# A change to a kernel

A Trainium2 kernel in Tile for eight cores. Each change is traced through the code before it is run; then its result is given, and at the end why.

## The inputs

From the reference program:

~~~python
kernel_name = 'mk_prb_d1_jaxref_r8_713634'
_drawn_inputs = setup_float32
def setup_float32(seed: int=0):
    np.random.seed(seed)
    _w = jnp.asarray
    def _L0_attn_setup():
        import math
        import jax, jax.numpy as jnp
        import numpy as np
        D_MODEL = 128
        N_HEADS = 16
        HEAD_DIM = D_MODEL // N_HEADS
        def build_rope_cache(seq_len, head_dim):
            half = head_dim // 2
            inv_freq = 1.0 / 10000.0 ** (jnp.arange(half, dtype=jnp.float32) / half)
            pos = jnp.arange(seq_len, dtype=jnp.float32)
            angles = jnp.outer(pos, inv_freq)
            return (jnp.cos(angles)[None, None], jnp.sin(angles)[None, None])
        def apply_rope(x, cos, sin):
            half = x.shape[-1] // 2
            x1, x2 = (x[..., :half], x[..., half:])
            return jnp.concatenate((x1 * cos - x2 * sin, x1 * sin + x2 * cos), axis=-1)
        key = jax.random.key(0)
        ks = jax.random.split(key, 5)
        B, S = (2, 256)
        bound = 1.0 / math.sqrt(D_MODEL)
        x = jax.random.normal(ks[0], (B, S, D_MODEL), dtype=jnp.float32)
        qkv_w = jax.random.uniform(ks[1], (3 * D_MODEL, D_MODEL), minval=-bound, maxval=bound, dtype=jnp.float32)
        qkv_b = jax.random.uniform(ks[2], (3 * D_MODEL,), minval=-bound, maxval=bound, dtype=jnp.float32)
        out_w = jax.random.uniform(ks[3], (D_MODEL, D_MODEL), minval=-bound, maxval=bound, dtype=jnp.float32)
        out_b = jax.random.uniform(ks[4], (D_MODEL,), minval=-bound, maxval=bound, dtype=jnp.float32)
        return {'x': x, 'qkv_w': qkv_w, 'qkv_b': qkv_b, 'out_w': out_w, 'out_b': out_b}
    _L0_attn_in = _L0_attn_setup()
    def _L0_ffn_setup():
        import jax, jax.numpy as jnp
        import numpy as np
        TOP_K = 2
        key = jax.random.key(0)
        ks = jax.random.split(key, 6)
        B, S, D, F, E = (2, 256, 128, 512, 8)
        sd = 1.0 / np.sqrt(D)
        sf = 1.0 / np.sqrt(F)
        return {'x': jax.random.normal(ks[0], (B, S, D), jnp.float32), 'gate_w': jax.random.normal(ks[1], (D, E), jnp.float32) * sd, 'w1': jax.random.normal(ks[2], (E, D, F), jnp.float32) * sd, 'b1': jax.random.normal(ks[3], (E, F), jnp.float32) * 0.01, 'w2': jax.random.normal(ks[4], (E, F, D), jnp.float32) * sf, 'b2': jax.random.normal(ks[5], (E, D), jnp.float32) * 0.01}
    _L0_ffn_in = _L0_ffn_setup()
    _d = {'L0_attn_x': _L0_attn_in['x'], 'L0_attn_qkv_w': _L0_attn_in['qkv_w'], 'L0_attn_qkv_b': _L0_attn_in['qkv_b'], 'L0_attn_out_w': _L0_attn_in['out_w'], 'L0_attn_out_b': _L0_attn_in['out_b'], 'L0_ffn_gate_w': _L0_ffn_in['gate_w'], 'L0_ffn_w1': _L0_ffn_in['w1'], 'L0_ffn_b1': _L0_ffn_in['b1'], 'L0_ffn_w2': _L0_ffn_in['w2'], 'L0_ffn_b2': _L0_ffn_in['b2']}
    _x0 = _d['L0_attn_x']
    _d['L0_attn_x'] = jax.random.normal(jax.random.fold_in(jax.random.key(0), 1), (8, 512, 128), dtype=_x0.dtype)
    del _x0
    return _d
def setup_float32(seed=0):
    import zlib
    import numpy as np
    out = dict(_drawn_inputs(seed))
    spreads = {}
    factors = {'L0_ffn_b1': 8.0, 'L0_ffn_b2': 8.0}
    for name, (base, spread) in spreads.items():
        noise = np.random.default_rng([zlib.crc32(name.encode()), seed]).standard_normal(out[name].shape)
        drawn = base * np.exp(spread * noise) if base else spread * noise
        out[name] = jnp.asarray(drawn.astype(out[name].dtype))
    for name, factor in factors.items():
        out[name] = (out[name] * factor).astype(out[name].dtype)
    return out
def setup_inputs():
    return {k: jnp.asarray(v).astype(jnp.bfloat16) for k, v in setup_float32(0).items()}
~~~

## The kernel

This version passes the check below.

~~~python
import numpy as np
import ml_dtypes
from contextlib import ExitStack
from concourse import bass, mybir
from concourse.libnrt import PhysicalAddress, logical_to_physical_core_id
from concourse.replica_groups import get_dma_mask_from_physical
BF = mybir.dt.bfloat16
F32 = mybir.dt.float32
U32 = mybir.dt.uint32
ACT = mybir.ActivationFunctionType
ALU = mybir.AluOpType
ENG = mybir.EngineType
S, D, H, HD = 512, 128, 16, 8
E, F = 8, 512
NT = S // 128
CAP = 56
SAFE = 64.0
BIG = 3.0e38
A_ID, A_CS, A_END = 0, 256, 768
B_TRI, B_HM, B_I8, B_IS, B_CS, B_END = 0, 128, 640, 648, 1160, 1672
def input_shard_spec():
    return {"L0_attn_x": (("core_a", "core_b", "hbm"), None, None)}
def _tables():
    half = HD // 2
    inv = (1.0 / 10000.0 ** (np.arange(half, dtype=np.float32) / half)).astype(np.float32)
    ang = np.outer(np.arange(S, dtype=np.float32), inv)
    cs = np.zeros((128, 2, S), np.float32)
    for p in range(128):
        cs[p, 0] = np.cos(ang[:, p % 4])
        cs[p, 1] = np.sin(ang[:, p % 4]) * (-1.0 if p % 8 < 4 else 1.0)
    a = np.zeros((128, A_END), np.float32)
    a[:, 0:128] = np.eye(128)
    for p in range(128):
        a[p ^ 4, 128 + p] = 1.0
    a[:, A_CS:] = cs[:, :, 0:256].reshape(128, 512)
    b = np.zeros((128, B_END), np.float32)
    k = np.arange(128)[:, None]
    q = np.arange(128)[None, :]
    b[:, B_TRI : B_TRI + 128] = k <= q
    for p in range(128):
        j = (p % 32) // 8
        b[p, B_HM + j * 128 : B_HM + (j + 1) * 128] = 1.0
    b[:, B_I8 : B_I8 + 8] = np.arange(8)
    s = np.arange(1, 65)
    b[:, B_IS : B_IS + 512] = np.repeat(np.where(s <= CAP, s, -1), 8)
    b[:, B_CS:] = cs[:, :, 256:512].reshape(128, 512)
    return a.astype(ml_dtypes.bfloat16), b.astype(ml_dtypes.bfloat16)
def _head_blocks():
    p = np.arange(128)
    return (p[:, None] // HD == p[None, :] // HD).astype(ml_dtypes.bfloat16)
def _phys(logical, node):
    return PhysicalAddress.from_phys(logical_to_physical_core_id(logical, node), node_id=node)
def _to_rank0(arm):
    dst = _phys(arm.logical - arm.logical % 8, arm.node_id_4)
    return dict(
        pid=dst.pnc,
        routing_id=dst.rid,
        dma_engine_mask=get_dma_mask_from_physical(arm.pa.phys, dst.phys),
    )
def kernel(tc, ins, outs):
    nc = tc.nc
    x_d = ins["L0_attn_x"]
    qkvw_d, qkvb_d = ins["L0_attn_qkv_w"], ins["L0_attn_qkv_b"]
    ow_d, ob_d = ins["L0_attn_out_w"], ins["L0_attn_out_b"]
    gw_d = ins["L0_ffn_gate_w"]
    w1_d, b1_d, w2_d, b2_d = ins["L0_ffn_w1"], ins["L0_ffn_b1"], ins["L0_ffn_w2"], ins["L0_ffn_b2"]
    out = outs[0]
    a_np, b_np = _tables()
    a_d = nc.inline_tensor(a_np, name="ctab_a")
    b_d = nc.inline_tensor(b_np, name="ctab_b")
    blk_d = nc.inline_tensor(_head_blocks(), name="cblk")
    z_d = nc.inline_tensor(np.zeros((1, E * F), ml_dtypes.bfloat16), name="czero")
    with ExitStack() as es:
        P = es.enter_context(tc.sbuf_pool(name="per", bufs=1))
        W = es.enter_context(tc.sbuf_pool(name="work", bufs=3))
        PS = es.enter_context(tc.psum_pool(name="ps", bufs=3))
        PM = es.enter_context(tc.psum_pool(name="pm", bufs=2))
        def psS(shape=(128, 2, 512), dt=F32):
            return PS.tile(list(shape), dt, name="psS", tag="psS")
        def psM(shape, dt=F32):
            return PM.tile(shape, dt, name="psM", tag="psM")
        mm = nc.tensor.matmul
        V = nc.vector
        PO = nc.gpsimd
        x_sb = P.tile([128, NT, D], BF, name="x_sb")
        xr = x_d[0, :, :].rearrange("(c p) d -> p c d", p=128)
        ta = P.tile([128, A_END], BF, name="ta")
        tb = P.tile([128, B_END], BF, name="tb")
        wq_sb = P.tile([128, 2, D], BF, name="wq_sb")
        wvo_sb = P.tile([128, 2, D], BF, name="wvo_sb")
        gw_sb = P.tile([128, E], BF, name="gw_sb")
        w1_sb = P.tile([128, E, F], BF, name="w1_sb")
        w2_sb = P.tile([128, E, 4, D], BF, name="w2_sb")
        bq = P.tile([128, D], BF, name="bq")
        wl = P.tile([128, E, F], BF, name="wl")
        w1m = P.tile([128, E, F], BF, name="w1m")
        bo = P.tile([128, D], BF, name="bo")
        warm = P.tile([128, 512], BF, name="warm")
        blk = P.tile([128, 128], BF, name="blk")
        es.enter_context(tc.manual_schedule(engines={ENG.PE, ENG.Activation, ENG.DVE, ENG.SP, ENG.Pool}))
        nc.scalar.preload_act_table_set("natural_log_exp_and_others")
        V.memset(bq[:], 0.0)
        V.memset(warm[:], 0.0)
        nc.sync.dma_start(out=x_sb[:, 0:2, :], in_=xr[:, 0:2, :])
        nc.scalar.dma_start(out=ta[:], in_=a_d[:])
        nc.sync.dma_start(out=wq_sb[:], in_=qkvw_d[0:256, :].rearrange("(t p) d -> p t d", p=128))
        PO.dma_start(out=x_sb[:, 2:4, :], in_=xr[:, 2:4, :])
        nc.sync.dma_start(out=bq[0:6:2, :], in_=qkvb_d[:].rearrange("(t d) -> t d", t=3))
        bsrc = qkvb_d[:].rearrange("(t h f i) -> t h f i", t=3, f=2, i=4)
        bdst = bq[1:5:2, :].rearrange("p (h f i) -> p h f i", f=2, i=4)
        nc.scalar.dma_start(out=bdst[:, :, 0, :], in_=bsrc[0:2, :, 1, :])
        nc.scalar.dma_start(out=bdst[:, :, 1, :], in_=bsrc[0:2, :, 0, :])
        PO.dma_start(out=gw_sb[:], in_=gw_d[:, :])
        nc.sync.dma_start(out=tb[:], in_=b_d[:])
        nc.sync.dma_start(out=wvo_sb[:, 0, :], in_=qkvw_d[256:384, :])
        nc.sync.dma_start(out=wvo_sb[:, 1, :], in_=ow_d[:, :])
        eps = P.tile([128, 1], F32, name="eps")
        V.memset(eps[:], 1e-5)
        V.memset(bo[:], 0.0)
        ones_mat = P.tile([128, 128], BF, name="ones_mat")
        V.memset(ones_mat[:], 1.0)
        vp = P.tile([128, NT, H, 9], BF, name="vp")
        PO.memset(vp[:], 1.0)
        PO.dma_start(out=blk[:], in_=blk_d[:])
        PO.dma_start(out=bo[0:8, :], in_=b2_d[:, :])
        PO.dma_start(out=bo[8:9, :], in_=ob_d[:].unsqueeze(0))
        gatep = P.tile([128, NT, 128], BF, name="gatep")
        PO.memset(gatep[:], 0.0)
        PO.memset(gatep[:, :, 8:9], 1.0)
        nc.sync.dma_start(out=w1_sb[0:127, :, :], in_=w1_d[:, 0:127, :].rearrange("e d f -> d e f"))
        nc.sync.dma_start(out=w1_sb[127:128, :, :], in_=b1_d[:, :].unsqueeze(0))
        nc.sync.dma_start(out=wl[127:128, :, :].rearrange("p e f -> p (e f)"), in_=z_d[:])
        nc.sync.dma_start(out=wl[0:127, :, :], in_=w1_d[:, 127, :].unsqueeze(0).broadcast_to([127, E, F]))
        nc.sync.dma_start(out=w2_sb[:], in_=w2_d[:, :, :].rearrange("e (c f) d -> f e c d", f=128))
        ident = ta[:, 0:128]
        idperm = ta[:, 0:256]
        csA = ta[:, A_CS:A_END].rearrange("p (s n) -> p s n", s=2)
        csB = tb[:, B_CS:B_END].rearrange("p (s n) -> p s n", s=2)
        tri = tb[:, B_TRI : B_TRI + 128]
        hmask = tb[:, B_HM : B_HM + 512].rearrange("p (j n) -> p j n", j=4)
        iota8 = tb[:, B_I8 : B_I8 + 8]
        iotas = tb[:, B_IS : B_IS + 512].rearrange("p (s e) -> p s e", e=8)
        pwarm = psM([128, 512])
        for _ in range(6):
            mm(pwarm[:], lhsT=warm[:, 0:128], rhs=warm[:], start=True, stop=True)
        st6 = P.tile([128, NT, 6], F32, name="st6")
        mv = P.tile([128, NT, 2], F32, name="mv")
        lnv = P.tile([128, NT], F32, name="lnv")
        rstd = P.tile([128, NT], F32, name="rstd")
        xn = P.tile([128, NT, D], BF, name="xn")
        xnT = P.tile([128, S], BF, name="xnT")
        xT = P.tile([128, S], BF, name="xT")
        wqk = P.tile([128, 2, 2, 128], BF, name="wqk")
        wvo = P.tile([128, 2, 128], BF, name="wvo")
        wvT, woT = wvo[:, 0, :], wvo[:, 1, :]
        def stats(c0):
            for c in (c0, c0 + 1):
                V.bn_stats(st6[:, c, :], x_sb[:, c, :])
            for c in (c0, c0 + 1):
                V.bn_aggr(mv[:, c, :], st6[:, c, :])
        def rst(c0):
            nc.scalar.activation(lnv[:, c0 : c0 + 2], mv[:, c0 : c0 + 2, 1], ACT.Ln, bias=eps[:])
            nc.scalar.activation(rstd[:, c0 : c0 + 2], lnv[:, c0 : c0 + 2], ACT.Exp, scale=-0.5)
        def norm(c0):
            for c in (c0, c0 + 1):
                V.tensor_scalar(
                    xn[:, c, :], x_sb[:, c, :], mv[:, c, 0:1], rstd[:, c : c + 1], op0=ALU.subtract, op1=ALU.mult
                )
        def trans(c0, src, dst, copy):
            px = psM([128, 2, 128], BF)
            for c in range(2):
                nc.tensor.transpose(px[:, c, :], src[:, c0 + c, :], ident)
            copy(dst[:, c0 * 128 : c0 * 128 + 256], px[:].rearrange("p c t -> p (c t)"))
        rot = P.tile([128, 2, S], BF, name="rot")
        qm = P.tile([128, 4, S], BF, name="qm")
        kT = rot[:, 1, :]
        def qk_bias(ts, pq4=None):
            if pq4 is None:
                pq4 = psS()[:].rearrange("p t (s n) -> p t s n", s=2)
            for t in ts:
                mm(
                    pq4[:, t, :, :],
                    lhsT=bq[:],
                    rhs=ident[:, 2 * t : 2 * t + 2].unsqueeze(2).broadcast_to([128, 2, 256]),
                    start=True,
                    stop=False,
                    skip_group_check=True,
                )
            return pq4
        def qk(c0, pq4):
            n0 = c0 * 128
            for t in range(2):
                for s in range(2):
                    mm(
                        pq4[:, t, s, :],
                        lhsT=wqk[:, t, s, :],
                        rhs=xnT[:, n0 : n0 + 256],
                        start=False,
                        stop=(s == 1),
                        skip_group_check=True,
                    )
            return pq4
        def rope_mul(c0, pq4, lo, n):
            c = csA if c0 == 0 else csB
            tt = W.tile([128, 2, 2, n], BF, name="tt")
            V.tensor_tensor(
                tt[:],
                pq4[:, :, :, lo : lo + n],
                c[:, :, lo : lo + n].unsqueeze(1).broadcast_to([128, 2, 2, n]),
                op=ALU.mult,
            )
            return tt
        def rope_add(c0, tt, lo, n, mid=lambda: None):
            o = c0 * 128 + lo
            V.tensor_tensor(rot[:, :, o : o + n], tt[:, :, 0, :], tt[:, :, 1, :], op=ALU.add)
            mid()
            V.tensor_tensor(
                qm[:, :, o : o + n],
                rot[:, 0, o : o + n].unsqueeze(1).broadcast_to([128, 4, n]),
                hmask,
                op=ALU.mult,
            )
        def rope(c0, pq4, lo, n):
            rope_add(c0, rope_mul(c0, pq4, lo, n), lo, n)
        def vproj(c0):
            pv = psM([128, 2, 128])
            for c in range(2):
                n0 = (c0 + c) * 128
                mm(pv[:, c, :], lhsT=xnT[:, n0 : n0 + 128], rhs=wvT, start=True, stop=False)
                mm(pv[:, c, :], lhsT=ident[:, 4:5].broadcast_to([128, 128]), rhs=bq[:], start=False, stop=True)
            return pv
        def vcopy(c0, pv):
            V.tensor_copy(vp[:, c0 : c0 + 2, :, 0:8], pv[:].rearrange("p c (h d) -> p c h d", d=8))
        scale = 1.0 / float(np.sqrt(HD))
        aT = P.tile([128, NT, 128], BF, name="aT")
        po_of = {}
        pend = []
        def keep_warm(o, first):
            mm(o, lhsT=warm[:, 0:128], rhs=warm[:, 0 : o.shape[-1]], start=first, stop=first, skip_group_check=True)
        def score_mm(qb, kb, gp):
            ps = psS()
            for gi in range(2):
                g = gp * 2 + gi
                mm(
                    ps[:, gi, :].rearrange("p (j q) -> p j q", j=4),
                    lhsT=kT[32 * g : 32 * g + 32, kb * 128 : (kb + 1) * 128],
                    rhs=qm[32 * g : 32 * g + 32, :, qb * 128 : (qb + 1) * 128],
                    start=True,
                    stop=True,
                )
            return ps
        def expo(qb, kb, gp, ps):
            pT = W.tile([128, 8, 128], BF, name="pT", bufs=8)
            nc.scalar.activation(pT[:], ps[:].rearrange("p g (j q) -> p (g j) q", j=4), ACT.Exp, scale=scale)
            if kb == qb:
                PO.affine_select(
                    pT[:],
                    pT[:],
                    pattern=[[0, 8], [1, 128]],
                    base=0,
                    channel_multiplier=-1,
                    compare_op=ALU.is_ge,
                    fill=0.0,
                )
            pend.append((qb, kb, gp, pT))
        def score(qb, kb, gp):
            expo(qb, kb, gp, score_mm(qb, kb, gp))
        def score2(qb, kb):
            pss = [score_mm(qb, kb, gp) for gp in range(2)]
            for gp in range(2):
                expo(qb, kb, gp, pss[gp])
        def av(n=1, dummies=0):
            for _ in range(n):
                qb, kb, gp, pT = pend.pop(0)
                if qb not in po_of:
                    bank = psM([128, 512])
                    po_of[qb] = [bank[:, 0 : H * 9].rearrange("p (h d) -> p h d", d=9), 0, bank]
                po, done, bank = po_of[qb]
                total = (qb + 1) * 2
                for hh in range(8):
                    mm(
                        po[:, gp * 8 + hh, :],
                        lhsT=pT[:, hh, :],
                        rhs=vp[:, kb, gp * 8 + hh, :],
                        start=(done == 0 and hh == 0),
                        stop=(done == total - 1 and hh == 7),
                        skip_group_check=True,
                    )
                po_of[qb][1] += 1
                for _ in range(dummies):
                    keep_warm(bank[:, 144:512], False)
        def finish(qb):
            po = po_of[qb][0]
            rec = W.tile([128, H], F32, name="rec")
            V.reciprocal(rec[:], po[:, :, 8])
            at = W.tile([128, H, 8], BF, name="at")
            V.tensor_tensor(at[:], po[:, :, 0:8], rec[:].unsqueeze(2).broadcast_to([128, H, 8]), op=ALU.mult)
            return at
        def finish_t(qb, at):
            pat = psM([128, 128], BF)
            nc.tensor.transpose(pat[:], at[:].rearrange("p h d -> p (h d)"), ident)
            V.tensor_copy(aT[:, qb, :], pat[:])
        rs = P.tile([128, 2], BF, name="rs")
        chk = P.tile([1, 4], F32, name="chk")
        flag = P.tile([1, 2], mybir.dt.int32, name="flag")
        limit = (SAFE / ((D + 1) * scale)) ** 2
        def gram():
            pg = psM([128, 2, 128])
            for t in range(2):
                mm(pg[:, t, :], lhsT=wqk[:, t, 0, :], rhs=wqk[:, t, 0, :], start=True, stop=False)
                mm(pg[:, t, :], lhsT=bq[:], rhs=bq[:], start=False, stop=True)
            return pg
        def gram_bound(pg):
            gm = W.tile([128, 2, 128], F32, name="gm", bufs=1)
            V.tensor_tensor(gm[:], pg[:], blk[:].unsqueeze(1).broadcast_to([128, 2, 128]), op=ALU.mult)
            yield
            with nc.allow_low_precision(reason="a bound with a wide margin"):
                V.tensor_reduce(rs[:], gm[:], axis=mybir.AxisListType.X, op=ALU.add, apply_absolute_value=True)
        def check_mm(sel):
            pc = psM([1, 2 * 128 + NT * 8])
            for t in range(2):
                mm(pc[:, t * 128 : (t + 1) * 128], lhsT=rs[:, t : t + 1], rhs=ident, start=True, stop=True)
            mm(pc[:, 256:], lhsT=ones_mat[:, 0:1], rhs=sel[:].rearrange("p c e -> p (c e)"), start=True, stop=True)
            V.tensor_reduce(
                chk[:, 0:2], pc[:, 0:256].rearrange("p (t n) -> p t n", t=2), axis=mybir.AxisListType.X, op=ALU.max
            )
            V.tensor_reduce(chk[:, 2:3], pc[:, 256:], axis=mybir.AxisListType.X, op=ALU.max)
            V.tensor_tensor(chk[:, 3:4], chk[:, 0:1], chk[:, 1:2], op=ALU.mult)
            V.tensor_scalar(flag[:, 1:2], chk[:, 3:4], limit, None, op0=ALU.is_gt)
            V.scalar_tensor_tensor(
                flag[:, 0:1], chk[:, 2:3], CAP + 0.5, flag[:, 1:2], op0=ALU.is_gt, op1=ALU.max
            )
        stats(0)
        rst(0)
        pw = psS()
        trans(0, x_sb, xT, nc.scalar.copy)
        for t in range(2):
            mm(pw[:, 0, t * 256 : (t + 1) * 256], lhsT=wq_sb[:, t, :], rhs=idperm, start=True, stop=True)
        norm(0)
        nc.scalar.copy(wqk[:].rearrange("p t s d -> p (t s d)"), pw[:, 0, :])
        pqA = qk_bias((0,))
        trans(0, xn, xnT, V.tensor_copy)
        qk_bias((1,), pqA)
        stats(2)
        qk(0, pqA)
        rst(2)
        rope(0, pqA, 0, 128)
        for t in range(2):
            mm(pw[:, 1, t * 128 : (t + 1) * 128], lhsT=wvo_sb[:, t, :], rhs=ident, start=True, stop=True)
        nc.scalar.copy(wvo[:].rearrange("p t d -> p (t d)"), pw[:, 1, 0:256])
        trans(2, x_sb, xT, nc.scalar.copy)
        psg = psM([128, 512])
        psg8 = psg[:, 0 : (NT + 1) * 8].rearrange("p (c e) -> p c e", e=8)
        keep_warm(psg[:, 64:512], True)
        keep_warm(psg[:, 64:512], True)
        score2(0, 0)
        norm(2)
        ropeA = rope_mul(0, pqA, 128, 128)
        trans(2, xn, xnT, V.tensor_copy)
        for c in range(NT):
            mm(psg8[:, c, :], lhsT=xT[:, c * 128 : (c + 1) * 128], rhs=gw_sb[:], start=True, stop=True)
        mm(psg8[:, NT, :], lhsT=ones_mat[:], rhs=gw_sb[:], start=True, stop=True)
        lg = P.tile([128, NT, 8], F32, name="lg")
        sgw = P.tile([128, 8], F32, name="sgw")
        rope_add(0, ropeA, 128, 128, lambda: V.tensor_copy(sgw[:], psg8[:, NT, :]))
        pqB = qk_bias((0, 1))
        pvA = vproj(0)
        score2(1, 1)
        qk(2, pqB)
        V.tensor_tensor(
            lg[:],
            sgw[:].unsqueeze(1).broadcast_to([128, NT, 8]),
            mv[:, :, 0:1].broadcast_to([128, NT, 8]),
            op=ALU.mult,
        )
        vcopy(0, pvA)
        V.tensor_tensor(lg[:], psg8[:, 0:NT, :], lg[:], op=ALU.subtract)
        m8 = P.tile([128, NT, 8], F32, name="m8")
        i8 = P.tile([128, NT, 8], U32, name="i8")
        for c in range(NT):
            V.max(m8[:, c, :], lg[:, c, :])
        for c in range(NT):
            V.max_index(i8[:, c, :], m8[:, c, :], lg[:, c, :])
        ropeB0 = rope_mul(2, pqB, 0, 128)
        ropeB1 = rope_mul(2, pqB, 128, 128)
        PO.memset(xn[:, :, 127:128], 1.0)
        dd = P.tile([128, NT], F32, name="dd")
        idf = P.tile([128, NT, 2], F32, name="idf")
        eq = P.tile([128, NT, 2, 8], F32, name="eq")
        sel = P.tile([128, NT, 8], BF, name="sel")
        ed = P.tile([128, NT], F32, name="ed")
        gw12 = P.tile([128, NT, 2], F32, name="gw12")
        pos = P.tile([128, NT, 8], BF, name="pos")
        G = P.tile([128, NT, 64, 8], BF, name="G")
        Gw = P.tile([128, NT, 8, 64], BF, name="Gw")
        xgT = P.tile([128, E, NT, CAP], BF, name="xgT")
        def fold(e, eng=V):
            eng.tensor_tensor(w1m[:, e, :], w1_sb[:, e, :], wl[:, e, :], op=ALU.subtract)
        pvB = vproj(2)
        score(1, 0, 0)
        def diffs():
            V.tensor_tensor(dd[:], m8[:, :, 1], m8[:, :, 0], op=ALU.subtract)
            V.tensor_copy(idf[:], i8[:, :, 0:2])
        rope_add(2, ropeB0, 0, 128, diffs)
        score(1, 0, 1)
        av(2)
        V.tensor_tensor(dd[:], dd[:], rstd[:], op=ALU.mult)
        V.tensor_tensor(
            eq[:],
            iota8.unsqueeze(1).unsqueeze(1).broadcast_to([128, NT, 2, 8]),
            idf[:].unsqueeze(3).broadcast_to([128, NT, 2, 8]),
            op=ALU.is_equal,
        )
        score(2, 2, 0)
        vcopy(2, pvB)
        V.tensor_tensor(sel[:], eq[:, :, 0, :], eq[:, :, 1, :], op=ALU.add)
        nc.scalar.activation(ed[:], dd[:], ACT.Exp)
        fold(0, PO)
        score(2, 2, 1)
        at0 = finish(0)
        pp = psM([128, 32])
        mm(pp[:], lhsT=tri, rhs=sel[:].rearrange("p c e -> p (c e)"), start=True, stop=True)
        V.tensor_tensor(pos[:].rearrange("p c e -> p (c e)"), pp[:], sel[:].rearrange("p c e -> p (c e)"), op=ALU.mult)
        def onehot(c):
            V.tensor_tensor(
                G[:, c, :, :], iotas, pos[:, c, :].unsqueeze(1).broadcast_to([128, 64, 8]), op=ALU.is_equal
            )
        def weigh(eng, c):
            eng.tensor_tensor(
                Gw[:, c, :, :].rearrange("p e s -> p s e"),
                G[:, c, :, :],
                gatep[:, c, 0:8].unsqueeze(1).broadcast_to([128, 64, 8]),
                op=ALU.mult,
            )
        pxg_of = {}
        def gather_mm(c2):
            pxg = pxg_of[c2] = psS()
            for ci in range(2):
                c = c2 * 2 + ci
                mm(
                    pxg[:, ci, 0 : CAP * 8],
                    lhsT=xn[:, c, :],
                    rhs=G[:, c, 0:CAP, :].rearrange("p s e -> p (s e)"),
                    start=True,
                    stop=True,
                )
        def gather_copy(c2):
            V.tensor_copy(
                xgT[:, :, c2 * 2 : c2 * 2 + 2, :].rearrange("p e c s -> p c e s"),
                pxg_of[c2][:, :, 0 : CAP * 8].rearrange("p c (s e) -> p c e s", e=8),
            )
        GT = P.tile([128, NT, 4, 128], BF, name="GT")
        gT = P.tile([128, NT, 128], BF, name="gT")
        ysb = P.tile([128, 4, NT, D], BF, name="ysb")
        hT = P.tile([128, E, 4 * NT * CAP + 8], BF, name="hT")
        PO.memset(hT[:, :, 4 * NT * CAP :], 0.0)
        def all_experts(x_add, pos):
            gres = P.tile([128, NT, 8], F32, name="gres")
            V.tensor_scalar(gres[:], pos[:], CAP + 0.5, None, op0=ALU.is_gt)
            V.tensor_tensor(gres[:], gres[:], gatep[:, :, 0:8], op=ALU.mult)
            V.memset(x_add[:], 0.0)
            xa = P.tile([128, S], BF, name="xa")
            px = psM([128, NT, 128], BF)
            for c in range(NT):
                nc.tensor.transpose(px[:, c, :], xn[:, c, :], ident)
            V.tensor_copy(xa[:], px[:].rearrange("p c t -> p (c t)"))
            hs = P.tile([128, 4, S], BF, name="hs")
            w1c = w1m[:].rearrange("p e (f n) -> p (e f) n", f=4)
            with tc.For_i(0, E, 1) as e:
                with tc.For_i(0, 4, 1) as f:
                    ph = psS()
                    mm(ph[:, 0, :], lhsT=w1c[:, bass.ds(e * 4 + f, 1), :], rhs=xa[:], start=True, stop=True)
                    nc.scalar.activation(hs[:, bass.ds(f, 1), :], ph[:, 0:1, :], ACT.Gelu)
                with tc.For_i(0, NT, 1) as c:
                    py = psM([128, D])
                    for f in range(4):
                        mm(
                            py[:],
                            lhsT=hs[:, f, bass.ds(c * 128, 128)],
                            rhs=w2_sb[:, bass.ds(e, 1), f, :],
                            start=(f == 0),
                            stop=(f == 3),
                        )
                    yg = W.tile([128, 1, D], F32, name="yg", bufs=2)
                    V.tensor_tensor(
                        yg[:],
                        py[:].unsqueeze(1),
                        gres[:, bass.ds(c, 1), bass.ds(e, 1)].broadcast_to([128, 1, D]),
                        op=ALU.mult,
                    )
                    V.tensor_tensor(x_add[:, bass.ds(c, 1), :], x_add[:, bass.ds(c, 1), :], yg[:], op=ALU.add)
            V.tensor_tensor(x_sb[:], x_sb[:], x_add[:], op=ALU.add)
        def safe_attention(x_add):
            neg = P.tile([128, 128], BF, name="neg")
            V.tensor_scalar(neg[:], tri, -1.0, BIG, op0=ALU.add, op1=ALU.mult)
            cm = P.tile([128, NT, S], BF, name="cm")
            V.memset(cm[:], -BIG)
            pn = psM([128, 128], BF)
            nc.tensor.transpose(pn[:], neg[:], ident)
            for qb in range(NT):
                V.tensor_copy(cm[:, qb, qb * 128 : (qb + 1) * 128], pn[:])
                if qb:
                    V.memset(cm[:, qb, 0 : qb * 128], 0.0)
            qh = P.tile([128, S], BF, name="qh")
            asl = P.tile([128, NT, H, HD], BF, name="asl")
            hcol = blk[:].rearrange("p (h d) -> p h d", d=HD)
            with tc.For_i(0, H, 1) as h:
                V.tensor_tensor(qh[:], rot[:, 0, :], hcol[:, bass.ds(h, 1), 0].broadcast_to([128, S]), op=ALU.mult)
                with tc.For_i(0, NT, 1) as qb:
                    sc = psS()
                    mm(sc[:, 0, :], lhsT=qh[:, bass.ds(qb * 128, 128)], rhs=kT, start=True, stop=True)
                    ss = W.tile([128, 1, S], F32, name="ss", bufs=2)
                    V.tensor_tensor(ss[:], sc[:, 0:1, :], cm[:, bass.ds(qb, 1), :], op=ALU.add)
                    nm = W.tile([128, 2], F32, name="nm", bufs=2)
                    V.tensor_reduce(nm[:, 0:1], ss[:], axis=mybir.AxisListType.XY, op=ALU.max)
                    V.tensor_scalar(nm[:, 0:1], nm[:, 0:1], -scale, None, op0=ALU.mult)
                    pe = W.tile([128, NT, 128], BF, name="pe", bufs=2)
                    nc.scalar.activation(
                        pe[:].rearrange("p c n -> p (c n)"), ss[:, 0, :], ACT.Exp, scale=scale, bias=nm[:, 0:1]
                    )
                    pt = psM([128, NT, 128], BF)
                    for c in range(NT):
                        nc.tensor.transpose(pt[:, c, :], pe[:, c, :], ident)
                    pts = W.tile([128, NT, 128], BF, name="pts", bufs=2)
                    V.tensor_copy(pts[:], pt[:])
                    po = psM([128, 9])
                    for c in range(NT):
                        mm(
                            po[:],
                            lhsT=pts[:, c, :],
                            rhs=vp[:, c, bass.ds(h, 1), :],
                            start=(c == 0),
                            stop=(c == NT - 1),
                        )
                    V.reciprocal(nm[:, 1:2], po[:, 8:9])
                    V.tensor_tensor(
                        asl[:, bass.ds(qb, 1), bass.ds(h, 1), :].rearrange("p a b d -> p (a b) d"),
                        po[:, 0:8].unsqueeze(1),
                        nm[:, 1:2].unsqueeze(2).broadcast_to([128, 1, 8]),
                        op=ALU.mult,
                    )
            for qb in range(NT):
                pt = psM([128, 128], BF)
                nc.tensor.transpose(pt[:], asl[:, qb, :, :].rearrange("p h d -> p (h d)"), ident)
                V.tensor_copy(qh[:, qb * 128 : (qb + 1) * 128], pt[:])
                pf = psM([128, D])
                mm(pf[:], lhsT=qh[:, qb * 128 : (qb + 1) * 128], rhs=woT, start=True, stop=True)
                V.tensor_tensor(x_sb[:, qb, :], pf[:], x_sb[:, qb, :], op=ALU.add)
            V.memset(aT[:, 0:3, :], 0.0)
            V.memset(vp[:, :, :, 0:8], 0.0)
            V.memset(qm[:, :, 384:512], 0.0)
        def up(e):
            ph = psS()
            phr = ph[:].rearrange("p a (f n) -> p (a f) n", f=2)[:, :, 0 : NT * CAP]
            for fc in range(4):
                mm(
                    phr[:, fc, :],
                    lhsT=w1m[:, e, fc * 128 : (fc + 1) * 128],
                    rhs=xgT[:, e, :, :].rearrange("p c s -> p (c s)"),
                    start=True,
                    stop=True,
                )
            nc.scalar.activation(
                hT[:, e, 0 : 4 * NT * CAP].rearrange("p (f n) -> p f n", f=4), phr, ACT.Gelu
            )
        def down(e2, cp):
            py = psM([128, 2, D])
            for ci in range(2):
                c = cp * 2 + ci
                for fc in range(4):
                    for p in range(2):
                        lo = fc * NT * CAP + c * CAP
                        mm(
                            py[p * 64 : p * 64 + 64, ci, :],
                            lhsT=hT[:, e2 * 2 + p, lo : lo + 64],
                            rhs=w2_sb[:, e2 * 2 + p, fc, :],
                            start=(fc == 0),
                            stop=(fc == 3),
                        )
            V.tensor_copy(ysb[:, e2, cp * 2 : cp * 2 + 2, :], py[:])
        def scat(cp):
            pgt = psM([128, 2, 4, 128], BF)
            for ci in range(2):
                c = cp * 2 + ci
                for e2 in range(4):
                    nc.tensor.transpose(
                        pgt[:, ci, e2, :], Gw[:, c, 2 * e2 : 2 * e2 + 2, :].rearrange("p e s -> p (e s)"), ident
                    )
            V.tensor_copy(GT[:, cp * 2 : cp * 2 + 2, :, :], pgt[:])
        score(2, 0, 0)
        av(2)
        onehot(0)
        V.tensor_scalar(dd[:], ed[:], 1.0, None, op0=ALU.add)
        onehot(1)
        V.reciprocal(gw12[:, :, 0], dd[:])
        score(2, 0, 1)
        gather_mm(0)
        onehot(2)
        V.tensor_tensor(gw12[:, :, 1], gw12[:, :, 0], ed[:], op=ALU.mult)
        onehot(3)
        V.tensor_tensor(eq[:], eq[:], gw12[:].unsqueeze(3).broadcast_to([128, NT, 2, 8]), op=ALU.mult)
        gather_copy(0)
        V.tensor_tensor(gatep[:, :, 0:8], eq[:, :, 0, :], eq[:, :, 1, :], op=ALU.add)
        av(2)
        score2(2, 1)
        fold(1, PO)
        weigh(PO, 0)
        weigh(PO, 1)
        fold(6, PO)
        fold(7, PO)
        weigh(PO, 2)
        weigh(PO, 3)
        gather_mm(1)
        at1 = finish(1)
        finish_t(0, at0)
        pd = psM([128, 512])
        for _ in range(3):
            keep_warm(pd[:], True)
        gather_copy(1)
        finish_t(1, at1)
        keep_warm(pd[:], True)
        fold(2)
        up(0)
        pg = gram()
        rope_add(2, ropeB1, 128, 128)
        fold(3)
        bound = gram_bound(pg)
        next(bound)
        up(1)
        av(2)
        fold(4)
        for _ in bound:
            pass
        up(2)
        check_mm(sel)
        av(2)
        fold(5)
        up(3)
        av(2)
        at2 = finish(2)
        scat(0)
        up(4)
        finish_t(2, at2)
        pgg = psM([128, NT, 128], BF)
        for c in range(NT):
            nc.tensor.transpose(pgg[:, c, :], gatep[:, c, :], ident)
        V.tensor_copy(gT[:], pgg[:])
        up(5)
        down(0, 0)
        up(6)
        down(0, 1)
        up(7)
        need = nc.values_load(
            flag[0:1, 0:1], min_val=0, max_val=1, skip_runtime_bounds_check_because="written as a comparison result"
        )
        with tc.If(need > 0):
            x_add = P.tile([128, NT, D], F32, name="x_add")
            unsafe = nc.values_load(
                flag[0:1, 1:2], min_val=0, max_val=1, skip_runtime_bounds_check_because="written as a comparison result"
            )
            all_experts(x_add, pos)
            with tc.If(unsafe > 0):
                safe_attention(x_add)
        down(1, 0)
        down(1, 1)
        score2(3, 3)
        down(2, 0)
        down(2, 1)
        score2(3, 0)
        down(3, 0)
        down(3, 1)
        res = P.tile([128, NT, D], BF, name="res")
        acc3 = P.tile([128, D], F32, name="acc3")
        def combine(c):
            pf = psM([128, D])
            mm(pf[:], lhsT=gT[:, c, :], rhs=bo[:], start=True, stop=False)
            if c < 3:
                mm(pf[:], lhsT=aT[:, c, :], rhs=woT, start=False, stop=False)
            for e2 in range(4):
                mm(pf[:], lhsT=GT[:, c, e2, :], rhs=ysb[:, e2, c, :], start=False, stop=(e2 == 3))
            V.tensor_tensor(res[:, c, :] if c < 3 else acc3[:], pf[:], x_sb[:, c, :], op=ALU.add)
        combine(0)
        score2(3, 1)
        combine(1)
        scat(1)
        av(2)
        score2(3, 2)
        combine(2)
        combine(3)
        av(5)
        av(1)
        at3 = finish(3)
        finish_t(3, at3)
        pf = psM([128, D])
        mm(pf[:], lhsT=aT[:, 3, :], rhs=woT, start=True, stop=True)
        V.tensor_tensor(res[:, 3, :], pf[:], acc3[:], op=ALU.add)
        gath = P.tile([128, 8, NT, D], BF, name="gath")
        od = out[:, :, :].rearrange("b (c p) d -> p b c d", p=128)
        with tc.collective(replica_groups=[list(range(8))], shared_outs=[gath[:]], sems=NT) as cc:
            for arm in tc.SwitchCoreId([ENG.Pool, ENG.SP], n=128):
                r = arm.logical % 8
                if r != 0:
                    for qb in range(NT):
                        cc.remote_dma(gath[:, r, qb, :], res[:, qb, :], remote_sem=cc.sems[qb], **_to_rank0(arm))
                else:
                    cc.wait_entry_barrier(synchronizes=[])
                    n = 0
                    for s in range(1, 8):
                        sp = _phys(arm.logical + s, arm.node_id_4)
                        n += bin(get_dma_mask_from_physical(sp.phys, arm.pa.phys)).count("1")
                    for qb in range(NT):
                        nc.sync.dma_start(out=od[:, 0, qb, :], in_=res[:, qb, :])
                        cc.wait_inc(cc.sems[qb], n, acquire=[gath[:, 1:8, qb, :]])
                        nc.sync.dma_start(out=od[:, 1:8, qb, :], in_=gath[:, 1:8, qb, :])
~~~

## The check

Each version is built for the chip and then run in the instruction-level simulator with its race detector on. The run must end, and the outputs must be finite and agree with the reference within bounds. A version can fail by a data race, a semaphore race, a deadlock, NaN or inf, wrong values, a read of memory that it has not written, or a refusal by the build. The simulator fills memory that was never written with NaN and refuses most reads of bytes that still belong to an earlier tile. Tile gives a tile its slot at its first write; tiles of one tag take their slots in the order in which the code first writes them, while other ready work may be reordered; a deadlock over slots is found when the kernel is built. The race detector takes semaphore waits and drains, with what follows from them, as order. Queue order serves between TensorE's matmuls and transposes, except in the row-tile case below; on another engine it does not order a compute instruction's write after an earlier compute instruction's read, whatever the distance. It also counts as data races, when nothing orders them, two engines on one PSUM bank and 32-partition quadrant, reads included; two matmuls from different row tiles of one tiling mode into one bank and quadrant; and two Pool instructions in which different Q7 cores both read or both write the same 16 partitions, the cores being counted from each operand's start partition. A wait on an engine's compute instruction covers its earlier compute instructions. Most reads of SBUF or PSUM bytes last written under another tensor's name are refused, padding included.

## Change 1, to the kernel above

~~~diff
--- before.py
+++ after.py
@@ -74,11 +74,16 @@
         P = es.enter_context(tc.sbuf_pool(name="per", bufs=1))
         W = es.enter_context(tc.sbuf_pool(name="work", bufs=3))
         PS = es.enter_context(tc.psum_pool(name="ps", bufs=3))
-        PM = es.enter_context(tc.psum_pool(name="pm", bufs=2))
+        PM = es.enter_context(tc.psum_pool(name="pm", bufs=1))
         def psS(shape=(128, 2, 512), dt=F32):
             return PS.tile(list(shape), dt, name="psS", tag="psS")
-        def psM(shape, dt=F32):
-            return PM.tile(shape, dt, name="psM", tag="psM")
+        bank = {"last": 0, "held": None}
+        def psM(shape, dt=F32, hold=False):
+            b = 1 - (bank["last"] if bank["held"] is None else bank["held"])
+            bank["last"] = b
+            if hold:
+                bank["held"] = b
+            return PM.tile(shape, dt, name=f"psM{b}", tag=f"psM{b}")
         mm = nc.tensor.matmul
         V = nc.vector
         PO = nc.gpsimd
@@ -273,9 +278,9 @@
             for _ in range(n):
                 qb, kb, gp, pT = pend.pop(0)
                 if qb not in po_of:
-                    bank = psM([128, 512])
-                    po_of[qb] = [bank[:, 0 : H * 9].rearrange("p (h d) -> p h d", d=9), 0, bank]
-                po, done, bank = po_of[qb]
+                    pb = psM([128, 512], hold=True)
+                    po_of[qb] = [pb[:, 0 : H * 9].rearrange("p (h d) -> p h d", d=9), 0, pb]
+                po, done, pb = po_of[qb]
                 total = (qb + 1) * 2
                 for hh in range(8):
                     mm(
@@ -288,9 +293,10 @@
                     )
                 po_of[qb][1] += 1
                 for _ in range(dummies):
-                    keep_warm(bank[:, 144:512], False)
+                    keep_warm(pb[:, 144:512], False)
         def finish(qb):
             po = po_of[qb][0]
+            bank["held"] = None
             rec = W.tile([128, H], F32, name="rec")
             V.reciprocal(rec[:], po[:, :, 8])
             at = W.tile([128, H, 8], BF, name="at")
@@ -418,6 +424,7 @@
         fold(0, PO)
         score(2, 2, 1)
         at0 = finish(0)
+        av(2)
         pp = psM([128, 32])
         mm(pp[:], lhsT=tri, rhs=sel[:].rearrange("p c e -> p (c e)"), start=True, stop=True)
         V.tensor_tensor(pos[:].rearrange("p c e -> p (c e)"), pp[:], sel[:].rearrange("p c e -> p (c e)"), op=ALU.mult)
@@ -427,27 +434,25 @@
             )
         def weigh(eng, c):
             eng.tensor_tensor(
-                Gw[:, c, :, :].rearrange("p e s -> p s e"),
-                G[:, c, :, :],
-                gatep[:, c, 0:8].unsqueeze(1).broadcast_to([128, 64, 8]),
+                Gw[:, c, :, :],
+                G[:, c, :, :].rearrange("p s e -> p e s"),
+                gatep[:, c, 0:8].unsqueeze(2).broadcast_to([128, 8, 64]),
                 op=ALU.mult,
             )
         pxg_of = {}
-        def gather_mm(c2):
-            pxg = pxg_of[c2] = psS()
-            for ci in range(2):
-                c = c2 * 2 + ci
-                mm(
-                    pxg[:, ci, 0 : CAP * 8],
-                    lhsT=xn[:, c, :],
-                    rhs=G[:, c, 0:CAP, :].rearrange("p s e -> p (s e)"),
-                    start=True,
-                    stop=True,
-                )
-        def gather_copy(c2):
+        def gather_mm(c):
+            pxg = pxg_of[c] = psM([128, 64 * 8])
+            mm(
+                pxg[:, 0 : CAP * 8],
+                lhsT=xn[:, c, :],
+                rhs=G[:, c, 0:CAP, :].rearrange("p s e -> p (s e)"),
+                start=True,
+                stop=True,
+            )
+        def gather_copy(c):
             V.tensor_copy(
-                xgT[:, :, c2 * 2 : c2 * 2 + 2, :].rearrange("p e c s -> p c e s"),
-                pxg_of[c2][:, :, 0 : CAP * 8].rearrange("p c (s e) -> p c e s", e=8),
+                xgT[:, :, c, :].rearrange("p e s -> p s e"),
+                pxg_of[c][:, 0 : CAP * 8].rearrange("p (s e) -> p s e", e=8),
             )
         GT = P.tile([128, NT, 4, 128], BF, name="GT")
         gT = P.tile([128, NT, 128], BF, name="gT")
@@ -590,66 +595,68 @@
         score(2, 0, 0)
         av(2)
         onehot(0)
+        at1 = finish(1)
+        gather_mm(0)
         V.tensor_scalar(dd[:], ed[:], 1.0, None, op0=ALU.add)
         onehot(1)
         V.reciprocal(gw12[:, :, 0], dd[:])
+        gather_copy(0)
+        V.tensor_tensor(gw12[:, :, 1], gw12[:, :, 0], ed[:], op=ALU.mult)
         score(2, 0, 1)
-        gather_mm(0)
+        gather_mm(1)
         onehot(2)
-        V.tensor_tensor(gw12[:, :, 1], gw12[:, :, 0], ed[:], op=ALU.mult)
+        V.tensor_tensor(eq[:], eq[:], gw12[:].unsqueeze(3).broadcast_to([128, NT, 2, 8]), op=ALU.mult)
+        gather_copy(1)
+        V.tensor_tensor(gatep[:, :, 0:8], eq[:, :, 0, :], eq[:, :, 1, :], op=ALU.add)
+        gather_mm(2)
         onehot(3)
-        V.tensor_tensor(eq[:], eq[:], gw12[:].unsqueeze(3).broadcast_to([128, NT, 2, 8]), op=ALU.mult)
-        gather_copy(0)
-        V.tensor_tensor(gatep[:, :, 0:8], eq[:, :, 0, :], eq[:, :, 1, :], op=ALU.add)
-        av(2)
+        gather_copy(2)
+        gather_mm(3)
         score2(2, 1)
         fold(1, PO)
-        weigh(PO, 0)
-        weigh(PO, 1)
-        fold(6, PO)
-        fold(7, PO)
-        weigh(PO, 2)
-        weigh(PO, 3)
-        gather_mm(1)
-        at1 = finish(1)
+        for c in range(NT):
+            weigh(PO, c)
+        gather_copy(3)
         finish_t(0, at0)
+        fold(2)
+        finish_t(1, at1)
+        up(0)
+        fold(3)
+        av(2)
+        rope_add(2, ropeB1, 128, 128)
+        up(1)
         pd = psM([128, 512])
-        for _ in range(3):
+        for _ in range(2):
             keep_warm(pd[:], True)
-        gather_copy(1)
-        finish_t(1, at1)
-        keep_warm(pd[:], True)
-        fold(2)
-        up(0)
         pg = gram()
-        rope_add(2, ropeB1, 128, 128)
-        fold(3)
+        fold(4)
         bound = gram_bound(pg)
         next(bound)
-        up(1)
-        av(2)
-        fold(4)
+        up(2)
+        av(1)
+        fold(5)
         for _ in bound:
             pass
-        up(2)
+        keep_warm(pd[:], True)
+        av(2)
+        up(3)
         check_mm(sel)
-        av(2)
-        fold(5)
-        up(3)
-        av(2)
+        av(1)
+        fold(6)
+        up(4)
+        fold(7)
         at2 = finish(2)
-        scat(0)
-        up(4)
-        finish_t(2, at2)
         pgg = psM([128, NT, 128], BF)
         for c in range(NT):
             nc.tensor.transpose(pgg[:, c, :], gatep[:, c, :], ident)
         V.tensor_copy(gT[:], pgg[:])
         up(5)
+        finish_t(2, at2)
         down(0, 0)
         up(6)
+        scat(0)
+        up(7)
         down(0, 1)
-        up(7)
         need = nc.values_load(
             flag[0:1, 0:1], min_val=0, max_val=1, skip_runtime_bounds_check_because="written as a comparison result"
         )
~~~

### Trace

**Step 1. Hunks in order.**
1. `PM` goes to `bufs=1`. `psM` picks tag `psM0` or `psM1` from a dict `bank` (`last`, `held`), so there are two tags of one slot each.
2. `av` renames its local tile to `pb` and takes it with `hold=True`.
3. `keep_warm` in `av` uses `pb`. `finish` sets `bank["held"] = None`.
4. `av(2)` is added after `finish(0)`, before `pp`.
5. `weigh` is written in e-s order. `gather_mm` and `gather_copy` work one chunk at a time, on `psM([128, 512])` in place of `psS`.
6. The section from `score(2, 0, 0)` to `values_load` is reordered: gathers, folds, `pd`, `gram`, `check_mm`, `up`, `finish_t`, `scat`.

**Step 2. Space in PSUM.** `PS` holds 3 slots of 2x512 fp32, which is 4 KiB each and 6 banks in all. `PM` formerly held 2 slots of one bank. Now it has two tags of one slot, again 2 banks. The sum is 8, the number of banks a partition has by the Trainium skill's PSUM page. The largest tile, `pgt` [128,2,4,128] in BF, is 2048 bytes, one bank. Space closes.

**Step 3. Name scope.** In `av` the local is `pb`, so `bank` is not shadowed. `finish` and `psM` only assign into the dict. No unbound name results.

**Step 4. Which tag does each early `psM` call get?** Start: `last=0`, `held=None`.
- `pwarm`: tag 1.
- `trans(0, x_sb, ...)`: tag 0.
- `trans(0, xn, ...)`: tag 1.
- `trans(2, x_sb, ...)`: tag 0.
- `psg`: tag 1.
- `trans(2, xn, ...)`: tag 0.
- `pvA = vproj(0)`: tag 1.

Each of the first five predecessors on a tag has its last access printed ahead of the successor's first write. For example, the tag 0 tile of `trans(2, x_sb, xT, nc.scalar.copy)` is copied out before `trans(2, xn, ...)` writes.

**Step 5. Is `psg` finished with when `pvA` takes tag 1?** Its accessors are the `keep_warm` calls, the `psg8` matmuls, the `sgw` copy inside `rope_add`, and `V.tensor_tensor(lg[:], psg8[:, 0:NT, :], lg[:], op=ALU.subtract)`. That last one stands after `pvA = vproj(0)`. On DVE the code order there is: the `lg` multiply, `vcopy(0, pvA)`, then the subtract.

So the first matmul of `pvA` on PE needs the one slot of `psM1`, which is given up only after the subtract on DVE. The subtract is behind `vcopy(0, pvA)`, and that copy reads what the `pvA` matmuls write. The chain is PE `pvA` -> DVE subtract -> DVE `vcopy` -> PE `pvA`, a cycle if DVE keeps code order.

`tc.manual_schedule(engines={ENG.PE, ENG.Activation, ENG.DVE, ...})` names DVE, which points to code order. What the call does internally is not printed. Before the change, one tag with two slots let `pvA` take the slot of the already copied `px`, with no need of the one under `psg`. If DVE could be reordered, the subtract could run ahead of `vcopy`, since it needs only `lg` and `psg8`. So the cycle rests on the fixed order.

**Step 6. `hold`, middle trips.** After `pvA` (tag 1), `pvB` gets tag 0.
- `av(2)` for block 0 gets tag 1 and holds it. `vcopy(0, pvA)` is ahead in code.
- `finish(0)` clears the hold.
- The new `av(2)` pops (1,1,0) and (1,1,1). Block 1 gets tag 0, held, and `vcopy(2, pvB)` is ahead of it.
- `pp` gets tag 1, after `finish(0)` has read block 0.
- The next `av(2)` pops (1,0,0) and (1,0,1), so the total of 4 for block 1 is met before `at1 = finish(1)`.

No two holds overlap here.

**Step 7. Gathers.**
- `gather_mm(0)` is on tag 0, after `finish(1)`.
- `gather_mm(1)` is on tag 1, after `pp` is read into `pos`.
- `gather_mm(2)` is on tag 0, with `gather_copy(0)` ahead.
- `gather_mm(3)` is on tag 1, with `gather_copy(1)` ahead.

Each `onehot(c)` precedes its matmul. `CAP * 8` is 448 fp32, within one bank. `gather_copy` writes [128, 56, 8] from [128, 56, 8], so the shapes agree. `up(0)` comes after all four copies. `weigh` writes the same elements of `Gw` in another loop order, from SBUF operands, which Pool may read. This place closes.

**Step 8. Is `pd` finished with when `gram` takes its tile?** `finish_t(0)` gets tag 0 and `finish_t(1)` tag 1. Then `av(2)` starts block 2 on tag 0 and holds it until `finish(2)`, so every `psM` call between gets tag 1.
- `pd = psM([128, 512])`: tag 1, written by two `keep_warm` calls.
- `pg = gram()`: tag 1, the only slot, still owned by `pd`.
- After the loop `for _ in bound: pass` comes `keep_warm(pd[:], True)`, another PE write into `pd`.

A tile's release depends on all of its accessors, so `pd` gives up the slot only after that last `keep_warm`. It stands on PE behind the `gram` matmuls, which need the slot. PE would wait on an instruction later in its own stream. This is a second cycle, on one engine.

In the code before the change only `finish_t(1, at1)` took a `psM` tile between the `pd` writes, and the second slot served it. There `gram` followed the last of them.

**Step 9. Remaining places.**
- `check_mm` takes tag 1 after both reads of `pg` have been written in the code: `next(bound)` does the only read of `pg`.
- Block 2 pops 2+1+2+1 = 6 entries, equal to `(2 + 1) * 2`, before `finish(2)`.
- `pgg` gets tag 0, `finish_t(2)` tag 1, `down(0, 0)` tag 0, `scat(0)` tag 1, `down(0, 1)` tag 0. Each earlier tile's copy is ahead.
- `fold(6)` and `fold(7)` now run on DVE before `up(6)` and `up(7)`.
- Block 3 begins at the `av(2)` after `scat(1)`. `combine(2)` and `combine(3)` take the other tag in turn, each read by its add first.

No further fault appears.

**Step 10. Weighing.** Two slot cycles stand out: `pvA` against `psg` (through DVE order), and `pg` against `pd` (within PE order). Both come from fixing each call to one single-slot tag while an older tile of that tag still has a later access. The `psg` cycle is first in code. The `pd` cycle needs only that PE keep its order. Races and values would matter only if the build got past these. Slot deadlocks are found when the kernel is built, so the forecast is a deadlock reported at build. The remaining doubt is whether the scheduler would move the late accesses ahead.

Verdict before the run: it deadlocks (chance of passing: 5 in 100).

### Result

The version deadlocked.

~~~text
concourse.bass_interp.DeadlockException: Deadlock detected!
Tile psM1_256 (needed by I-257, InstMatmult from kernel.py::234) is waiting for a slot of tag 'psM1' (without tag= or offset=, a tile's tag is its name) of pool 'pm' (bufs=1); all of that tag's slots are held by psM1_220.
If the tiles on a line above must be live at the same time, raise bufs= for their tag or give some of them another tag.
Core 0, ins I-258, InstMatmult from kernel.py::235 deadlocked waiting for instruction I-257, InstMatmult from kernel.py::234 to start in instruction I-258
Core 0, ins I-259, InstMatmult from kernel.py::234 deadlocked waiting for instruction I-258, InstMatmult from kernel.py::235 to start in instruction I-259
Core 0, ins I-260, InstMatmult from kernel.py::235 deadlocked waiting for instruction I-258, InstMatmult from kernel.py::235 to start in instruction I-260
Core 0, ins I-260, InstMatmult from kernel.py::235 deadlocked waiting for instruction I-259, InstMatmult from kernel.py::234 to start in instruction I-260
Core 0, ins I-262, InstMatmult from kernel.py::249 deadlocked waiting for instruction I-260, InstMatmult from kernel.py::235 to start in instruction I-262
Core 0, ins I-263, InstMatmult from kernel.py::249 deadlocked waiting for instruction I-262, InstMatmult from kernel.py::249 to start in instruction I-263
Core 0, ins I-265, InstMatmult from kernel.py::249 deadlocked waiting for instruction I-262, InstMatmult from kernel.py::249 to start in instruction I-265
Core 0, ins I-266, InstMatmult from kernel.py::249 deadlocked waiting for instruction I-265, InstMatmult from kernels/tile_own_f
~~~

## Trying a fix

Step 5 found it: `psM1_256`, needed by I-257, is the tile of `pvA`, and the holder `psM1_220` is `psg`. The repair must put the `psg8` subtract before `vproj(0)`. Step 8's `pd` slip is mended too, with a fresh tile after `pg` is read.

~~~diff
--- before.py
+++ after.py
@@ -371,5 +371,4 @@
         rope_add(0, ropeA, 128, 128, lambda: V.tensor_copy(sgw[:], psg8[:, NT, :]))
         pqB = qk_bias((0, 1))
-        pvA = vproj(0)
         score2(1, 1)
         qk(2, pqB)
@@ -380,6 +379,7 @@
             op=ALU.mult,
         )
+        V.tensor_tensor(lg[:], psg8[:, 0:NT, :], lg[:], op=ALU.subtract)
+        pvA = vproj(0)
         vcopy(0, pvA)
-        V.tensor_tensor(lg[:], psg8[:, 0:NT, :], lg[:], op=ALU.subtract)
         m8 = P.tile([128, NT, 8], F32, name="m8")
         i8 = P.tile([128, NT, 8], U32, name="i8")
@@ -638,5 +638,5 @@
         for _ in bound:
             pass
-        keep_warm(pd[:], True)
+        keep_warm(psM([128, 512])[:], True)
         av(2)
         up(3)
~~~

Both late accesses now precede the successor's first write, so neither slot waits on later work. Tag numbers stay the same, since no `psM` call lies between the old and new places of `vproj(0)`, and the extra tile takes tag 1 while block 2 holds tag 0. PSUM stays at 8 banks. Recounting the later tiles, loops included, shows each one read before its tag is reused; the remaining risk is a hidden fault in the reordered section. Chance of passing: 88 in 100.

The patched version passed the check.

The pass confirms that the two repairs together suffice; neither was run alone, and the patched version was not run on a chip. The patch cures both cycles. It gives up placing `vproj(0)` before `score2(1, 1)` and ahead of the subtract. The try's "must put the `psg8` subtract before `vproj(0)`" is too strict: by the code, moving the subtract ahead of `vcopy(0, pvA)` alone would also break that cycle, but this was not tested. The forecast's "Both late accesses now precede" is false for `pd`: that access went to a fresh tile. Nor is "each one read" true: that tile is only written.

## Why change 1 failed

A slot is freed only after every accessor of its tile, so a single-slot tag deadlocks when the older tile's last access is ordered behind work that needs the newer tile. The rule comes from Tile; the message names the waiting tile and the holder `psM1_220`, but not the access that keeps the holder's slot, which is the `psg8` subtract behind `vcopy(0, pvA)`. The first kernel has the same lines, but one tag with `bufs=2` let `pvA` take the slot of a `px` already copied out.

On a chip. The build stops while the instructions are being ordered, so no program exists and nothing reaches a chip.

The trace in hindsight. Steps 5 and 8 decided it. Step 4 is false: "Each of the first five predecessors on a tag has its last access printed ahead" counts `psg`, whose subtract stands after `pvA`, so it holds for four. Step 9 is false in "both reads of `pg`"; as its own sentence goes on to say, there is one, the multiply in `gram_bound`.

Step 5 leaned on the assumption that `tc.manual_schedule` keeps DVE order, and the result agrees with it. Step 8's second cycle, `pd` against `gram`, follows from the code, but the failing run stopped before it. The patched version mended it in the same try, so no run showed it alone.

To carry over. When a tag of several slots is split into single-slot tags, list the tag of every call. For each pair of successive tiles on a tag, check that the older tile's last access does not stand behind work that needs the newer one.
